# A change to a kernel

A Trainium2 kernel in raw Bass. Each change is traced through the code before it is run; then its result is given, and at the end why.

## The inputs

From the reference program:

~~~python
kernel_name = 'mk_recurrent_d1_jaxref_r8_b58ba0'
_drawn_inputs = setup_inputs
def setup_inputs(seed: int=0):
    np.random.seed(seed)
    _w = jnp.asarray
    def _L0_attn_setup():
        import jax, jax.numpy as jnp
        import numpy as np
        EMBED_DIM = 256
        NUM_HEADS = 32
        HEAD_DIM = EMBED_DIM // NUM_HEADS
        BATCH = 2
        SEQ_LEN = 256
        key = jax.random.key(seed)
        ks = jax.random.split(key, 5)
        scale = 1.0 / np.sqrt(EMBED_DIM)
        x = jax.random.normal(ks[0], (BATCH, SEQ_LEN, EMBED_DIM), dtype=jnp.float32)
        Wq = jax.random.normal(ks[1], (EMBED_DIM, EMBED_DIM), dtype=jnp.float32) * scale
        Wk = jax.random.normal(ks[2], (EMBED_DIM, EMBED_DIM), dtype=jnp.float32) * scale
        Wv = jax.random.normal(ks[3], (EMBED_DIM, EMBED_DIM), dtype=jnp.float32) * scale
        Wo = jax.random.normal(ks[4], (EMBED_DIM, EMBED_DIM), dtype=jnp.float32) * scale
        return {'x': x, 'Wq': Wq, 'Wk': Wk, 'Wv': Wv, 'Wo': Wo}
    _L0_attn_in = _L0_attn_setup()
    def _L0_ffn_setup():
        import jax, jax.numpy as jnp
        import numpy as np
        N_GROUP = 8
        TOPK_GROUP = 3
        TOP_K = 6
        ROUTED_SCALE = 1.0
        key = jax.random.key(seed)
        ks = jax.random.split(key, 8)
        B, S, H, I, E = (2, 256, 256, 128, 32)
        SI = 2 * I
        s = 0.02
        return {'hidden_states': jax.random.normal(ks[0], (B, S, H), jnp.float32), 'gate_weight': jax.random.normal(ks[1], (E, H), jnp.float32) * s, 'w1': jax.random.normal(ks[2], (E, I, H), jnp.float32) * s, 'w2': jax.random.normal(ks[3], (E, H, I), jnp.float32) * s, 'w3': jax.random.normal(ks[4], (E, I, H), jnp.float32) * s, 'sw1': jax.random.normal(ks[5], (SI, H), jnp.float32) * s, 'sw2': jax.random.normal(ks[6], (H, SI), jnp.float32) * s, 'sw3': jax.random.normal(ks[7], (SI, H), jnp.float32) * s}
    _L0_ffn_in = _L0_ffn_setup()
    _d = {'L0_attn_x': _L0_attn_in['x'], 'L0_attn_Wq': _L0_attn_in['Wq'], 'L0_attn_Wk': _L0_attn_in['Wk'], 'L0_attn_Wv': _L0_attn_in['Wv'], 'L0_attn_Wo': _L0_attn_in['Wo'], 'L0_ffn_gate_weight': _L0_ffn_in['gate_weight'], 'L0_ffn_w1': _L0_ffn_in['w1'], 'L0_ffn_w2': _L0_ffn_in['w2'], 'L0_ffn_w3': _L0_ffn_in['w3'], 'L0_ffn_sw1': _L0_ffn_in['sw1'], 'L0_ffn_sw2': _L0_ffn_in['sw2'], 'L0_ffn_sw3': _L0_ffn_in['sw3']}
    _x0 = _d['L0_attn_x']
    _d['L0_attn_x'] = jax.random.normal(jax.random.fold_in(jax.random.key(seed), 1), (8, 512, 256), dtype=_x0.dtype)
    del _x0
    return _d
def setup_inputs(seed=0):
    import zlib
    import numpy as np
    out = dict(_drawn_inputs(seed))
    spreads = {}
    factors = {'L0_attn_Wq': 7.196,
     'L0_attn_Wk': 7.267,
     'L0_attn_Wv': 7.167,
     'L0_attn_Wo': 7.189,
     'L0_ffn_gate_weight': 8.0,
     'L0_ffn_w1': 8.0,
     'L0_ffn_w2': 8.0,
     'L0_ffn_w3': 8.0,
     'L0_ffn_sw1': 7.606,
     'L0_ffn_sw2': 7.551,
     'L0_ffn_sw3': 7.53}
    for name, (base, spread) in spreads.items():
        noise = np.random.default_rng([zlib.crc32(name.encode()), seed]).standard_normal(out[name].shape)
        drawn = base * np.exp(spread * noise) if base else spread * noise
        out[name] = jnp.asarray(drawn.astype(out[name].dtype))
    for name, factor in factors.items():
        out[name] = (out[name] * factor).astype(out[name].dtype)
    return out
~~~

## The kernel

This version passes the check below. Parts that the changes do not touch are left out, as marked.

~~~python
from contextlib import ExitStack
import numpy as np
import concourse.bass as bass
from concourse import mybir
ALU = mybir.AluOpType
ACT = mybir.ActivationFunctionType
F32 = mybir.dt.float32
BF16 = mybir.dt.bfloat16
F16 = mybir.dt.float16
I32 = mybir.dt.int32
AX_X = mybir.AxisListType.X
P = 128
B, S, H = 8, 512, 256
T = B * S
TILES = T // P
TB = S // P
HC = H // P
E, I, SI = 32, 128, 256
GROUPS, TOP_GROUPS, TOP_K = 8, 3, 6
PER_GROUP = E // GROUPS
# ... lines 21 to 27 stand in the diff
ROW = H + EXTRA
C_WEIGHT, C_TOKEN, C_SLOT = H, H + E, H + E + 1
LAST_RING = 4
WEXP = HC * 2 * I + H
# ... lines 32 to 47 stand in the diff
    if not item.static:
        eng.sem_inc(waited, 1)
def rolled(eng, total, unroll, peel, body):
    for c in range(peel):
        body(Item(0, c, unroll))
# ... lines 53 to 71 stand in the diff
    loop_to = (total - most) // unroll * unroll
    for s in range(-most, loop_from):
        step(0, s)
# ... lines 75 to 81 stand in the diff
    with ExitStack() as ctx:
        def sb(name, shape, dt=F32):
            return ctx.enter_context(nc.sbuf_tensor(name, shape, dt))
        def sem(name):
            return ctx.enter_context(nc.semaphore(name))
# ... lines 87 to 90 left out
        acc_d = [nc.dram_tensor(f"acc{k}_d", [T + P, H], F32).ap() for k in range(ACCS)]
# ... lines 92 to 95 left out
        s_all = sb("s_all", [P, TILES * H])
# ... lines 97 to 102 left out
        def chunks(v, c=HC):
            return v.rearrange("p (c n) -> p c n", c=c)
        disp, xn, xnT = zip(*[(chunks(carve(TB * ROW), TB), chunks(carve(TB * H), TB), chunks(carve(HC * S)))
                              for _ in range(2)])
        raw_last = early[:, 0:EB * WEXP]
# ... lines 108 to 111 left out
        pad = sb("pad", [P, ROW])
        ident = sb("ident", [P, P])
        tri = sb("tri", [P, P], BF16)
        ones = sb("ones", [P, P], BF16)
        work = sb("work", [P, 9 * 512 + 2 * 1024])
        def part(at, n, c=None):
            return chunks(work[:, at:at + n], c) if c else work[:, at:at + n]
        g_s, a_s, p_s, r_s, m_s = (part(512 * k, 512, HC) for k in range(5))
        silu_s = [part(2560 + 512 * k, 512) for k in range(2)]
        hT_s = part(3584, 1024, HC)
# ... lines 122 to 132 stand in the diff
        gs, ggt, geq, gpref, gsel = (carve(gfull) for _ in range(5))
        expd = shifted
        cnt_et, inc_et, pos, wts = gt, eq, pref, scores
        sel16 = sb("sel16", [P, full], BF16)
        restart = sb("restart", [P, full])
# ... lines 138 to 153 left out
        w_off, w_col, w_row = tables
# ... lines 155 to 157 left out
        def last(k):
            return w_all[:, k * TB * H:(k + 1) * TB * H]
        accs_l = [[last((ACCS + 2) * k + n) for k in range(LAST_RING)] for n in range(ACCS)]
        g_l, o_l = ([last((ACCS + 2) * k + ACCS + n) for k in range(LAST_RING)] for n in range(2))
        ps = ctx.enter_context(nc.psum_tensor("ps", [P, 8, 512], F32))
        s_waited_dve, s_waited_pool, s_waited_sp = (sem(f"s_waited_{e}") for e in ("dve", "pool", "sp"))
        s_const = sem("s_const")
# ... lines 165 to 170 stand in the diff
        s_stats = sem("s_stats")
        s_ln = sem("s_ln")
        s_var = sem("s_var")
        s_std = sem("s_std")
# ... lines 175 to 183 left out
        s_sel = sem("s_sel")
        s_cnt = sem("s_cnt")
        s_pos = sem("s_pos")
# ... lines 187 to 192 left out
        s_g_ps, s_a_ps, s_s_ps, s_r_ps, s_m_ps = (sem(f"s_{n}_ps") for n in "gasrm")
        s_g, s_a, s_p, s_r, s_m = (sem(f"s_{n}") for n in "gaprm")
        s_ab_ps = sem("s_ab_ps")
        s_silu = sem("s_silu")
# ... lines 197 to 199 left out
        s_at_ps = sem("s_at_ps")
        s_at = sem("s_at")
# ... lines 202 to 206 left out
        s_zero = sem("s_zero")
# ... lines 208 to 210 left out
        s_ehThi, s_ehT, s_ey = (sem(n) for n in ("s_ehThi", "s_ehT", "s_ey"))
        s_add = sems("s_add", SLOT_RING)
# ... lines 213 to 215 left out
        s_out = sems("s_out", LAST_RING)
        def weights_of(b, low):
            return w16[:, bass.ds(b.n * (EB * 2 * WEXP), EB * 2 * WEXP)].rearrange(
                "p (e c) -> p e c", e=EB)[:, :, low * WEXP:(low + 1) * WEXP]
        def raw_weights(b, last):
            v = raw_last if last else w_all[:, bass.ds((b.n + 1) * (EB * WEXP), EB * WEXP)]
            return v.rearrange("p (e c) -> p e c", e=EB)
        block = ctx.enter_context(nc.Block())
        ENG = mybir.EngineType
        @block.sync
        def _(sp):
            for b in range(B):
                sp.dma_start(s_all[:, b * TB * H:(b + 1) * TB * H].rearrange("p (t c) -> p t c", c=H),
                             x_b[b]).then_inc(s_x[b], 16)
            def rows(b):
                sp.wait_ge(s_xn, b.n * TB + TB)
                settle(sp, s_waited_sp, b)
                if b.behind(2):
                    sp.wait_ge(s_disp[b.slot], b.rounds(16 * TB * TOP_K))
                sp.dma_start(disp[b.slot][:, :, 0:H], xn[b.slot]).then_inc(s_rows[b.slot], 16)
# ... lines 236 to 242 stand in the diff
                    sp.dma_start(table_d[k].rearrange("(c p) -> p c", p=P), table[:, k, :]).then_inc(s_table_d, 16)
            sp.wait_ge(s_table_d, 48)
            for k in range(3):
                sp.dma_start(tables[k][:, 1:1 + 2 * P], table_d[k:k + 1, :]).then_inc(s_tables, 16)
            sp.wait_ge(s_tables, 48)
            for k in range(2):
                sp.wait_ge(s_disp[k], 16 * TOP_K * TILES // 2)
            sp.wait_ge(s_pads, 32)
            sp.wait_ge(s_at, 2 * B)
            for k in range(2):
                sp.wait_ge(s_acc0[k], 16 * (B // 2))
            def load_slots(t, row):
# ... lines 255 to 269 stand in the diff
                for dst, src in zip(accs_l, acc_b):
                    sp.dma_start(dst[b.slot].rearrange("p (t c) -> p t c", c=H), src[b.n]).then_inc(s_fin[b.slot], 16)
            def store_out(b):
                sp.wait_ge(s_o, b.n + 1)
                sp.dma_start(out_b[b.n], o_l[b.slot].rearrange("p (t c) -> p t c", c=H)).then_inc(s_out[b.slot], 16)
            for c in range(LAST_RING):
                load_last(Item(0, c, LAST_RING))
            for c in range(B - LAST_RING):
                sp.wait_ge(s_gate, c + 1)
# ... lines 279 to 282 left out
            for k in range(LAST_RING):
                sp.wait_ge(s_out[k], 16 * (B // LAST_RING))
        @block.gpsimd
        def _(pool):
            pool.memset(ident[:], 0.0).then_inc(s_const, 1)
            pool.memset(pad[:], 0.0).then_inc(s_const, 1)
            pool.memset(tri[:], 1.0).then_inc(s_const, 1)
            pool.memset(ones[:], 1.0).then_inc(s_const, 1)
# ... lines 291 to 298 left out
            pool.affine_select(out=ident[:], in_=ident[:], compare_op=ALU.not_equal, fill=1.0,
                               base=0, pattern=[[-1, P]], channel_multiplier=1).then_inc(s_const, 1)
            pool.iota(pad[:, C_TOKEN:C_TOKEN + 1].bitcast(I32), pattern=[[0, 1]], base=T, channel_multiplier=1).then_inc(s_const, 1)
            pool.affine_select(out=tri[:], in_=tri[:], compare_op=ALU.is_gt, fill=0.0,
                               base=0, pattern=[[1, P]], channel_multiplier=-1).then_inc(s_const, 1)
            for r, n in ((restart, E), (restart4, TB), (restart8, GROUPS)):
                pool.memset(r[:].rearrange("p (t e) -> p t e", e=n)[:, :, 0:1], 0.0).then_inc(s_const, 1)
            def scatter_rows(b):
                pool.wait_ge(s_rows[b.slot], b.rounds(16) + 16)
                pool.wait_ge(s_extra, b.n + 1)
                settle(pool, s_waited_pool, b)
                for t in range(TB):
                    for k in range(TOP_K):
                        at = disp[b.slot][:, t, C_SLOT + k:C_SLOT + k + 1].bitcast(I32)
                        pool.indirect_dma_start(slots_d[:, :], bass.IndirectOffsetOnAxis(ap=at, axis=0),
                                                disp[b.slot][:, t, :], None, bounds_check=SLOTS - 1,
                                                oob_is_err=False).then_inc(s_disp[b.slot], 16)
            rolled(pool, B, 2, 0, scatter_rows)
            pool.wait_ge(s_zero, 16 * ACCS)
            def add_rows(t):
                if t.behind(ACCS):
                    pool.wait_ge(s_add[(t.slot - ACCS) % SLOT_RING], t.rounds(16, back=ACCS) + 16)
                pool.wait_ge(s_ey, t.n + 1)
# ... lines 322 to 328 stand in the diff
                pool.wait_ge(s_gate, b.n + 1)
                pool.tensor_tensor(g_l[b.slot], g_l[b.slot], s_all[:, bass.ds(b.n * (TB * H), TB * H)],
                                   ALU.mult).then_inc(s_sg, 1)
            rolled(pool, B, LAST_RING, 0, gate)
        @block.scalar
        def _(act):
# ... lines 335 to 338 left out
            def root(b):
                act.wait_ge(s_var, b.n + 1)
                act.activation(std[:], var[:], ACT.Sqrt).then_inc(s_std, 1)
            def turned(b):
                for n in range(2):
# ... lines 344 to 370 stand in the diff
                    act.wait_ge(s_y_ps, b.n * 2 + n + 1)
                    act.activation(y_s[b.slot][:, 2 * n:2 * n + 2, :],
                                   ps[:, 6 + n, :].rearrange("p (t c) -> p t c", c=H), ACT.Copy).then_inc(s_y, 1)
                act.wait_ge(s_r_ps, b.n + 1)
# ... lines 375 to 404 stand in the diff
                    act.wait_ge(s_eab_ps, t.n - 1)
                act.wait_ge(s_eT_ps, t.n + 1)
                act.activation(xT[t.slot % 2][:, 0], chunks(ps[:, t.slot % 2, 0:H]), ACT.Copy, scale=X_UP).then_inc(s_eThi, 1)
            def silu(t):
                if t.behind(2):
                    act.wait_ge(s_eh, t.n - 1)
                act.wait_ge(s_eab_ps, t.n + 1)
                act.activation(silu_e[t.slot % 2], ps[:, 2 + t.slot % 2, 0:I], ACT.Silu,
                               scale=1.0 / (X_UP * W_UP)).then_inc(s_esilu, 1)
            def turned_hidden(t):
                act.wait_ge(s_ehT_ps, t.n + 1)
                if t.behind(2):
                    act.wait_ge(s_ey_ps, t.n - 1)
# ... lines 418 to 427 stand in the diff
            def gate(b):
                act.wait_ge(s_sum, b.n * (ACCS - 1) + ACCS - 1)
                if b.behind(LAST_RING):
                    act.wait_ge(s_o, b.n - LAST_RING + 1)
                act.activation(g_l[b.slot], accs_l[0][b.slot], ACT.Silu).then_inc(s_gate, 1)
            rolled(act, B, LAST_RING, LAST_RING, gate)
        @block.tensor
        def _(pe):
            pe.wait_ge(s_const, 18)
            pe.wait_ge(s_gw, 16)
# ... lines 438 to 445 stand in the diff
                                              xn[b.slot][:, 2 * n + t, c * P:(c + 1) * P], ident[:])
                    mm.then_inc(s_xt_ps, 1)
                if b.behind(1):
                    pe.wait_ge(s_h, b.n * HC - 1)
                for t in range(TB):
                    if t % 2 == 0:
                        pe.wait_ge(s_xt, b.n * 2 + t // 2 + 1)
                    for c in range(HC):
# ... lines 454 to 459 stand in the diff
                        mm = pe.matmul(ps[:, bank, m * H:(m + 1) * H], lhs[:, k, m * P:(m + 1) * P], rhs[:, k, :],
                                       start=(k == 0), stop=(k == HC - 1))
                mm.then_inc(done, 1)
            def shared_up(b, m):
# ... lines 464 to 467 left out
                mm.then_inc(s_ab_ps, 1)
            def by_tile(b, bank, lhs, rhs, done):
                for n in range(2):
                    for t in range(2):
                        for k in range(HC):
                            at = (2 * n + t) * P
# ... lines 474 to 476 left out
            def batch(b, more=True):
                xb = xn[b.slot]
                if b.behind(1):
                    pe.wait_ge(s_m, b.n)
                for m in range(HC):
                    for t in range(TB):
                        mm = pe.matmul(ps[:, 0, m * H:(m + 1) * H], xb[:, t, m * P:(m + 1) * P], xb[:, t, :],
# ... lines 484 to 525 stand in the diff
            pe.wait_ge(s_wlo, B)
            pe.wait_ge(s_at, 2 * B)
            pe.wait_ge(s_y, 2 * B)
            def turn_rows(t):
                pe.wait_ge(s_slot[t.slot], t.rounds(16) + 16)
# ... lines 531 to 563 left out
        def _(dve):
            LN_STEPS = 8
            LINKS = 36
            def normal(b, var_done=None):
                base = b.n * LN_STEPS
                xb = s_all[:, bass.ds(b.n * (TB * H), TB * H)]
                for t in range(TB):
                    dve.bn_stats(stats[:, t, :], s_all[:, bass.ds(b.n * (TB * H) + t * H, H)]).then_inc(s_stats, 1)
                dve.wait_ge(s_stats, b.n * TB + TB)
                settle(dve, s_waited_dve, b)
                for t in range(TB):
                    ins = dve.bn_aggr(mv[:, t, :], stats[:, t, :])
                ins.then_inc(s_ln, 1)
                dve.wait_ge(s_ln, base + 1)
                dve.tensor_scalar(var[:], mv[:, :, 1], EPS, None, ALU.add).then_inc(s_var, 1)
            def normal_end(b):
                base = b.n * LN_STEPS
                dve.wait_ge(s_std, b.n + 1)
                dve.reciprocal(rough[:], std[:]).then_inc(s_ln, 1)
                dve.wait_ge(s_ln, base + 2)
                dve.tensor_tensor(newt[:], rough[:], rough[:], ALU.mult).then_inc(s_ln, 1)
                dve.wait_ge(s_ln, base + 3)
                dve.tensor_tensor(newt[:], newt[:], var[:], ALU.mult).then_inc(s_ln, 1)
                dve.wait_ge(s_ln, base + 4)
                dve.tensor_scalar(newt[:], newt[:], -0.5, 1.5, ALU.mult, ALU.add).then_inc(s_ln, 1)
                dve.wait_ge(s_ln, base + 5)
                dve.tensor_tensor(rstd[:], rough[:], newt[:], ALU.mult).then_inc(s_ln, 3)
                dve.wait_ge(s_ln, base + LN_STEPS)
                if b.behind(2):
                    dve.wait_ge(s_rows[b.slot], b.rounds(16))
                    dve.wait_ge(s_g_ps, b.n - 1)
                for t in range(TB):
                    dve.tensor_scalar(xn[b.slot][:, t, :], s_all[:, bass.ds(b.n * (TB * H) + t * H, H)],
                                      mv[:, t, 0:1], rstd[:, t:t + 1], ALU.subtract, ALU.mult).then_inc(s_xn, 1)
            links = {"n": 0, "b": None}
            def then(ins):
                links["n"] += 1
                ins.then_inc(s_chain, 1)
                dve.wait_ge(s_chain, links["b"].n * LINKS + links["n"])
            def by(v, n):
                return v.rearrange("p (t e) -> p t e", e=n)
            def spread(v, n):
                return v.unsqueeze(2).to_broadcast([P, v.shape[1], n])
            def choose(vals, n, k, above, same, prefix, chosen, again):
                settle(dve, s_waited_dve, links["b"])
                for t in range(TB):
                    ins = dve.max(top8[:, t, :], vals[:, t * n:(t + 1) * n])
# ... lines 611 to 619 left out
            def route(b):
                links["n"], links["b"] = 0, b
                dve.wait_ge(s_lg, b.n + 1)
                then(dve.tensor_reduce(row1[:], by(logits, E), AX_X, ALU.max))
                dve.tensor_tensor(by(shifted, E), by(logits, E), spread(row1[:], E), ALU.subtract).then_inc(s_shift, 1)
                dve.wait_ge(s_exp, b.n + 1)
                then(dve.tensor_reduce(row2[:], by(expd, E), AX_X, ALU.add))
                then(dve.reciprocal(row3[:], row2[:]))
                then(dve.tensor_tensor(by(scores, E), by(expd, E), spread(row3[:], E), ALU.mult))
                then(dve.tensor_reduce(gs, scores.rearrange("p (n g) -> p n g", g=PER_GROUP), AX_X, ALU.max))
                choose(gs, GROUPS, TOP_GROUPS, ggt, geq, gpref, gsel, restart8[:])
                then(dve.tensor_tensor(masked.rearrange("p (n g) -> p n g", g=PER_GROUP),
                                       scores.rearrange("p (n g) -> p n g", g=PER_GROUP),
                                       gsel.unsqueeze(2).to_broadcast([P, gfull, PER_GROUP]), ALU.mult))
                choose(masked, E, TOP_K, gt, eq, pref, sel, restart[:])
                dve.tensor_copy(sel16[:], sel).then_inc(s_sel, 1)
# ... lines 636 to 647 stand in the diff
                then(dve.tensor_tensor(pos, pos, sel, ALU.mult))
                settle(dve, s_waited_dve, b)
                for t in range(TB):
                    ins = dve.max(top8[:, t, :], pos[:, t * E:(t + 1) * E])
                then(ins)
                if b.behind(2):
                    dve.wait_ge(s_disp[b.slot], b.rounds(16 * TB * TOP_K))
# ... lines 655 to 662 left out
                ins = dve.tensor_tensor(d[:, :, C_WEIGHT:C_WEIGHT + E], by(wts, E), spread(row3[:], E), ALU.mult)
                ins.then_inc(s_extra, 1)
# ... lines 665 to 667 left out
            def hidden(b, m):
                dve.wait_ge(s_silu, b.n * HC + m + 1)
                dve.tensor_tensor(hT_s[:, m, :], silu_s[m], ps[:, 5 + 2 * m, :], ALU.mult).then_inc(s_h, 1)
            def low_weights(b, last):
                dve.wait_ge(s_whi, b.n + 1)
# ... lines 673 to 685 stand in the diff
                dve.wait_ge(s_mx, b.n + 1)
                dve.tensor_scalar(nmx[:], mx[:], -SCALE, None, ALU.mult).then_inc(s_nmx, 1)
                dve.wait_ge(s_ex, b.n * HC + HC)
                dve.reciprocal(rinv[:], rsum[:]).then_inc(s_ri, 1)
# ... lines 690 to 706 stand in the diff
                then(dve.tensor_tensor(used[:], first[:], used[:], ALU.subtract))
                then(dve.tensor_scalar(padded_i[:], used[:], float(P - 1), None, ALU.add))
                then(dve.tensor_scalar(padded_i[:], padded_i[:], -P, None, ALU.bitwise_and))
                then(dve.tensor_copy(padded[:], padded_i[:]))
                then(dve.tensor_tensor_scan(ends[:], padded[:], padded[:], 0.0, ALU.add, ALU.bypass))
                then(dve.scalar_tensor_tensor(shift[:], first[:], -1.0, ends[:], ALU.add, ALU.subtract))
                then(dve.tensor_scalar(ends[:], ends[:], 1.0 / P, None, ALU.mult))
                dve.memset(jump[:, E - 1:E], float(SLOTS))
                then(dve.tensor_tensor(jump[:, 0:E - 1], shift[:, 1:E], shift[:, 0:E - 1], ALU.subtract))
                for c in range(2):
                    ins = dve.tensor_scalar(pairs[:, c, :], ends[:], tile_f[:, c:c + 1], None, ALU.is_le)
                then(ins)
                dve.tensor_reduce(expert[:], pairs[:], AX_X, ALU.add)
                then(dve.tensor_tensor(jumps[:], pairs[:], jump[:].unsqueeze(1).to_broadcast([P, 2, E]), ALU.mult))
                then(dve.tensor_reduce(begin[:], jumps[:], AX_X, ALU.add))
                then(dve.scalar_tensor_tensor(begin[:], tile_f[:], float(P), begin[:], ALU.mult, ALU.add))
                then(dve.tensor_scalar(begin[:], begin[:], shift[:, 0:1], None, ALU.add))
                then(dve.tensor_scalar(expert[:], expert[:], float(E - 1), None, ALU.min))
# ... lines 725 to 748 stand in the diff
                                         ALU.mult, ALU.subtract).then_inc(s_eT, 1)
            def hidden_rows(t):
                dve.wait_ge(s_esilu, t.n + 1)
                if t.behind(2):
                    dve.wait_ge(s_ehT_ps, t.n - 1)
                dve.scalar_tensor_tensor(h_e[t.slot % 2], ps[:, 2 + t.slot % 2, I:2 * I], 1.0 / (X_UP * W_UP),
                                         silu_e[t.slot % 2], ALU.mult, ALU.mult).then_inc(s_eh, 1)
# ... lines 756 to 761 left out
            def sum_y(b):
                dve.wait_ge(s_fin[b.slot], b.rounds(16 * ACCS) + 16 * ACCS)
                a = [v[b.slot] for v in accs_l]
                for k in range(1, ACCS):
                    dve.tensor_tensor(a[0], a[0], a[k], ALU.add).then_inc(s_sum, 1)
                    if k < ACCS - 1:
                        dve.wait_ge(s_sum, b.n * (ACCS - 1) + k)
# ... lines 769 to 804 left out
~~~

## The check

Each version is built for the chip and then run in the instruction-level simulator with its race detector on. The run must end, and the outputs must be finite and agree with the reference within bounds. A version can fail by a data race, a semaphore race, a deadlock, NaN or inf, wrong values, a read of memory that it has not written, or a refusal by the build. The simulator fills memory that was never written with NaN and refuses most reads of bytes that still belong to an earlier tile. The race detector takes semaphore waits and drains, with what follows from them, as order. Queue order serves between TensorE's matmuls and transposes, except in the row-tile case below; on another engine it does not order a compute instruction's write after an earlier compute instruction's read, whatever the distance. It also counts as data races, when nothing orders them, two engines on one PSUM bank and 32-partition quadrant, reads included; two matmuls from different row tiles of one tiling mode into one bank and quadrant; and two Pool instructions in which different Q7 cores both read or both write the same 16 partitions, the cores being counted from each operand's start partition. A wait on an engine's compute instruction covers its earlier compute instructions. Most reads of SBUF or PSUM bytes last written under another tensor's name are refused, padding included.

## Change 1, to the kernel above

~~~diff
--- before.py
+++ after.py
@@ -21,7 +21,6 @@
 HEAD_DIM = 8
 SCALE = 1.0 / float(np.sqrt(HEAD_DIM))
 EPS = 1e-5
-SLOT_TILES = T * TOP_K // P + E
 REGION = P + T
 SLOTS = E * REGION + P
 EXTRA = 48
@@ -32,16 +31,18 @@
 EB = E // B
 X_UP, W_UP = 256.0, 64.0
 PARTS = ((0, 0), (0, 1), (1, 0))
-SLOT_RING = 8
-ACCS = 2
+SLOT_RING = 12
+OUT_RING = 6
+ACCS = 3
+SLOT_TILES = -(-(T * TOP_K // P + E) // SLOT_RING) * SLOT_RING
 class Item:
-    def __init__(self, base, c, unroll):
-        self.base, self.c, self.unroll = base, c, unroll
-        self.n = base + c
-        self.static = isinstance(base, int)
+    def __init__(self, round, c, unroll):
+        self.round, self.c, self.unroll = round, c, unroll
+        self.static = isinstance(round, int)
+        self.n = round * unroll + c
         self.slot = c % unroll
     def rounds(self, each, back=0):
-        return self.base * (each // self.unroll) + each * ((self.c - back) // self.unroll)
+        return self.round * each + each * ((self.c - back) // self.unroll)
     def behind(self, k):
         return not self.static or self.n >= k
 def settle(eng, waited, item):
@@ -53,19 +54,19 @@
     if peel < total:
         with eng.Fori(peel // unroll, total // unroll) as r:
             for c in range(unroll):
-                body(Item(r * unroll, c, unroll))
+                body(Item(r, c, unroll))
 def registers(nc, engine, table, at, n, most):
     return nc.values_load_multi_w_load_instructions(
         table[0:1, bass.ds(at + 1, n)], engines=[engine], min_val=0, max_val=most,
         skip_runtime_bounds_check_because="the tables' entries are bounded where they are computed")[1]
-def skewed(eng, total, stages, numbers=None, loop_from=2 * SLOT_RING, unroll=SLOT_RING):
+def skewed(eng, total, stages, numbers=None, loop_from=SLOT_RING, unroll=SLOT_RING):
     most = max(lead for _, lead in stages)
     least = min(lead for _, lead in stages)
-    def step(base, c, loaded=None):
+    def step(round, c, loaded=None):
         for stage, lead in stages:
-            if isinstance(base, int) and not 0 <= c + lead < total:
+            if isinstance(round, int) and not 0 <= c + lead < total:
                 continue
-            item = Item(base, c + lead, unroll)
+            item = Item(round, c + lead, unroll)
             if numbers:
                 item.number = loaded[c + lead - least] if loaded else lambda n=item.n: numbers(n, 1)[0]
             stage(item)
@@ -75,7 +76,7 @@
     with eng.Fori(loop_from // unroll, loop_to // unroll) as r:
         loaded = [lambda v=v: v for v in numbers(r * unroll + least, unroll + most - least)] if numbers else None
         for c in range(unroll):
-            step(r * unroll, c, loaded)
+            step(r, c, loaded)
     for s in range(loop_to, total - least):
         step(0, s)
 def gated_attention_moe(nc, x, wq, wk, wvT, wo, gwT, wexp, sw13T, sw2T, out):
@@ -122,11 +123,15 @@
         y_s = [part(4608 + 1024 * k, 1024, TB) for k in range(2)]
         mx, nmx, rsum, rinv = (sb(n, [P, HC]) for n in ("mx", "nmx", "rsum", "rinv"))
         slot = part(0, SLOT_RING * ROW, SLOT_RING)
-        xT = [part(2432 + 256 * k, 256).bitcast(F16).rearrange("p (s c n) -> p s c n", s=2, c=HC) for k in range(2)]
-        silu_e = [part(2944 + 128 * k, 128) for k in range(2)]
-        h_e = [part(3200 + 128 * k, 128) for k in range(2)]
-        hT_e = [chunks(part(3456 + 128 * k, 128).bitcast(F16), 2) for k in range(2)]
-        y_e = part(3712, SLOT_RING * H, SLOT_RING)
+        at = SLOT_RING * ROW
+        xT = [part(at + H * k, H).bitcast(F16).rearrange("p (s c n) -> p s c n", s=2, c=HC) for k in range(2)]
+        at += 2 * H
+        silu_e, h_e = ([part(at + (2 * n + k) * I, I) for k in range(2)] for n in range(2))
+        at += 4 * I
+        hT_e = [chunks(part(at + I * k, I).bitcast(F16), 2) for k in range(2)]
+        at += 2 * I
+        y_e = part(at, OUT_RING * H, OUT_RING)
+        assert at + OUT_RING * H <= work.shape[1]
         w16 = w_all[:].bitcast(F16)
         full, gfull = TB * E, TB * GROUPS
         logits, shifted, scores, masked, gt, eq, pref, sel = (carve(full) for _ in range(8))
@@ -165,6 +170,7 @@
         s_w = sem("s_w")
         s_gw = sem("s_gw")
         s_wexp = sem("s_wexp")
+        s_wlast = sem("s_wlast")
         s_whi = sem("s_whi")
         s_wlo = sem("s_wlo")
         s_x = sems("s_x", B)
@@ -236,7 +242,7 @@
             rolled(sp, B, 2, 2, rows)
             sp.wait_ge(s_disp[0], 16 * TOP_K * TILES // 2)
             sp.wait_ge(s_at, 2 * (B - 1))
-            sp.dma_start(raw_last, wexp[:, (B - 1) * EB * WEXP:]).then_inc(s_wexp, 16)
+            sp.dma_start(raw_last, wexp[:, (B - 1) * EB * WEXP:]).then_inc(s_wlast, 16)
             sp.wait_ge(s_table, 1)
             with nc.allow_non_contiguous_dma(reason="three small tables"):
                 for k in range(3):
@@ -255,15 +261,15 @@
                 if t.behind(SLOT_RING):
                     sp.wait_ge(s_add[t.slot], t.rounds(16))
                 sp.dma_start(slot[:, t.slot, :], slots_d[bass.ds(row, P), :]).then_inc(s_slot[t.slot], 16)
-            def round_of_slots(base):
-                for c, row in enumerate(registers(nc, ENG.SP, w_row, base, SLOT_RING, SLOTS - P)):
-                    load_slots(Item(base, c, SLOT_RING), row)
+            def round_of_slots(r):
+                for c, row in enumerate(registers(nc, ENG.SP, w_row, r * SLOT_RING, SLOT_RING, SLOTS - P)):
+                    load_slots(Item(r, c, SLOT_RING), row)
             round_of_slots(0)
             sp.wait_ge(s_wlo, B)
             sp.dma_start(x_last.rearrange("p (b t c) -> p b t c", t=TB, c=H),
                          x.rearrange("(b t p) c -> p b t c", t=TB, p=P)).then_inc(s_xl, 16)
             with sp.Fori(1, SLOT_TILES // SLOT_RING) as r:
-                round_of_slots(r * SLOT_RING)
+                round_of_slots(r)
             for k in range(SLOT_RING):
                 sp.wait_ge(s_add[k], 16 * (SLOT_TILES // SLOT_RING))
             def load_last(b):
@@ -322,7 +328,7 @@
                 settle(pool, s_waited_pool, t)
                 to = slot[:, t.slot, C_TOKEN:C_TOKEN + 1].bitcast(I32)
                 pool.indirect_dma_start(acc_d[t.slot % ACCS][:, :], bass.IndirectOffsetOnAxis(ap=to, axis=0),
-                                        y_e[:, t.slot, :], None, bounds_check=T + P - 1, oob_is_err=False,
+                                        y_e[:, t.slot % OUT_RING, :], None, bounds_check=T + P - 1, oob_is_err=False,
                                         compute_op=ALU.add).then_inc(s_add[t.slot], 16)
             rolled(pool, SLOT_TILES, SLOT_RING, SLOT_RING, add_rows)
             def gate(b):
@@ -344,27 +350,43 @@
                     act.wait_ge(s_xt_ps, b.n * 2 + n + 1)
                     act.activation(xnT[b.slot][:, :, 2 * n * P:(2 * n + 2) * P].rearrange("p c (t n) -> p t c n", t=2),
                                    ps[:, 2 + n, :].rearrange("p (t c n) -> p t c n", t=2, c=HC), ACT.Copy).then_inc(s_xt, 1)
+            def gate_scores(b):
                 act.wait_ge(s_lg_ps, b.n + 1)
                 if b.behind(1):
                     act.wait_ge(s_shift, b.n)
                 act.activation(logits, ps[:, 4, 0:full], ACT.Copy).then_inc(s_lg, 1)
-            def batch(b, last=False, normal=True):
                 act.wait_ge(s_shift, b.n + 1)
                 act.activation(expd, shifted, ACT.Exp).then_inc(s_exp, 1)
+            def high_weights(b, last):
+                if last:
+                    act.wait_ge(s_wlast, 16)
+                else:
+                    act.wait_ge(s_wexp, b.n * 16 + 16)
+                if b.behind(1):
+                    act.wait_ge(s_wlo, b.n)
+                act.activation(weights_of(b, 0), raw_weights(b, last), ACT.Copy, scale=W_UP).then_inc(s_whi, 1)
+            def batch(b, normal=True, last=False):
                 if not last:
                     act.dma_start(w_all[:, bass.ds((b.n + 1) * (EB * WEXP), EB * WEXP)],
                                   wexp[:, bass.ds(b.n * (EB * WEXP), EB * WEXP)]).then_inc(s_wexp, 16)
                 act.wait_ge(s_g_ps, b.n + 1)
                 act.activation(g_s, chunks(ps[:, 0, :]), ACT.Copy).then_inc(s_g, 1)
-                for m in range(HC):
-                    act.wait_ge(s_ab_ps, b.n * HC + m + 1)
-                    act.activation(silu_s[m], ps[:, 4 + 2 * m, :], ACT.Silu).then_inc(s_silu, 1)
+                act.wait_ge(s_ab_ps, b.n * HC + 1)
+                act.activation(silu_s[0], ps[:, 4, :], ACT.Silu).then_inc(s_silu, 1)
+                act.wait_ge(s_a_ps, b.n + 1)
+                act.activation(a_s, chunks(ps[:, 1, :]), ACT.Copy).then_inc(s_a, 1)
+                act.wait_ge(s_ab_ps, b.n * HC + 2)
+                act.activation(silu_s[1], ps[:, 6, :], ACT.Silu).then_inc(s_silu, 1)
                 if not last:
-                    turned(Item(b.base, b.c + 1, 2))
+                    turned(Item(b.round, b.c + 1, 2))
                 act.wait_ge(s_nmx, b.n + 1)
                 for c in range(HC):
                     act.activation(p_s[:, c, :], ps[:, 0, c * H:(c + 1) * H], ACT.Exp, bias=nmx[:, c:c + 1],
                                    scale=SCALE, accum_out=rsum[:, c:c + 1]).then_inc(s_ex, 1)
+                if last:
+                    high_weights(b, last)
+                else:
+                    gate_scores(Item(b.round, b.c + 1, 2))
                 for n in range(2):
                     if n == 0 and b.behind(2):
                         act.wait_ge(s_acc0[b.slot], b.rounds(16))
@@ -375,30 +397,37 @@
                 act.activation(r_s, chunks(ps[:, 1, :]), ACT.Copy).then_inc(s_r, 1)
                 act.wait_ge(s_y, b.n * 2 + 2)
                 act.dma_start(acc_b[0][b.n], y_s[b.slot]).then_inc(s_acc0[b.slot], 16)
+                act.wait_ge(s_m_ps, b.n + 1)
+                act.activation(m_s, chunks(ps[:, 0, :]), ACT.Copy).then_inc(s_m, 1)
+                for n in range(2):
+                    act.wait_ge(s_at_ps, b.n * 2 + n + 1)
+                    act.activation(s_all[:, bass.ds(b.n * (TB * H) + n * 2 * H, 2 * H)], ps[:, 2 + n, :], ACT.Copy).then_inc(s_at, 1)
                 if normal:
-                    root(Item(b.base, b.c + 2, 2))
-                act.wait_ge(s_wexp, b.n * 16 + 16)
-                if b.behind(1):
-                    act.wait_ge(s_wlo, b.n)
-                act.activation(weights_of(b, 0), raw_weights(b, last), ACT.Copy, scale=W_UP).then_inc(s_whi, 1)
+                    root(Item(b.round, b.c + 2, 2))
+                if not last:
+                    high_weights(b, last)
             root(Item(0, 0, 2))
+            turned(Item(0, 0, 2))
+            gate_scores(Item(0, 0, 2))
             root(Item(0, 1, 2))
-            turned(Item(0, 0, 2))
             act.wait_ge(s_const, 18)
             act.dma_start(acc_d[0][T:, :], pad[:, 0:H]).then_inc(s_zero, 16)
             act.dma_start(slots_d[E * REGION:, :], pad[:]).then_inc(s_pads, 16)
+            def zeros(a):
+                act.dma_start(a.rearrange("(t p) c -> p t c", p=P),
+                              pad[:, 0:H].unsqueeze(1).to_broadcast([P, TILES + 1, H])).then_inc(s_zero, 16)
             batch(Item(0, 0, 2))
             act.dma_start(slots_d[0:E * REGION, :].rearrange("(e r) c -> r e c", r=REGION)[0:P],
                           pad[:].unsqueeze(1).to_broadcast([P, E, ROW])).then_inc(s_pads, 16)
             batch(Item(0, 1, 2))
-            for a in acc_d[1:]:
-                act.dma_start(a.rearrange("(t p) c -> p t c", p=P),
-                              pad[:, 0:H].unsqueeze(1).to_broadcast([P, TILES + 1, H])).then_inc(s_zero, 16)
+            zeros(acc_d[1])
             with act.Fori(1, (B - 2) // 2) as r:
                 for c in range(2):
-                    batch(Item(r * 2, c, 2))
+                    batch(Item(r, c, 2))
+            for a in acc_d[2:]:
+                zeros(a)
             batch(Item(0, B - 2, 2), normal=False)
-            batch(Item(0, B - 1, 2), last=True, normal=False)
+            batch(Item(0, B - 1, 2), normal=False, last=True)
             act.wait_ge(s_tables, 48)
             def high_rows(t):
                 if t.behind(2):
@@ -418,10 +447,10 @@
                 act.activation(hT_e[t.slot % 2][:, 0], ps[:, 4 + t.slot % 2, 0:P], ACT.Copy).then_inc(s_ehThi, 1)
             def weigh(t):
                 column = t.number()
-                if t.behind(SLOT_RING):
-                    act.wait_ge(s_add[t.slot], t.rounds(16))
+                if t.behind(OUT_RING):
+                    act.wait_ge(s_add[(t.slot - OUT_RING) % SLOT_RING], t.rounds(16, back=OUT_RING) + 16)
                 act.wait_ge(s_ey_ps, t.n + 1)
-                act.activation(y_e[:, t.slot, :], ps[:, 6 + t.slot % 2, 0:H], ACT.Copy,
+                act.activation(y_e[:, t.slot % OUT_RING, :], ps[:, 6 + t.slot % 2, 0:H], ACT.Copy,
                                scale=slot[:, t.slot, bass.ds(column + C_WEIGHT, 1)]).then_inc(s_ey, 1)
             skewed(act, SLOT_TILES, [(high_rows, 2), (silu, 1), (turned_hidden, 0), (weigh, -1)],
                    lambda at, n: registers(nc, ENG.Activation, w_col, at, n, E - 1))
@@ -438,8 +467,8 @@
             def turn(b):
                 for n in range(2):
                     pe.wait_ge(s_xn, b.n * TB + 2 * n + 2)
-                    if n == 1 and b.behind(1):
-                        pe.wait_ge(s_pos, b.n)
+                    if n == 0 and b.behind(2):
+                        pe.wait_ge(s_at, b.n * 2 - 2)
                     for t in range(2):
                         for c in range(HC):
                             mm = pe.transpose(ps[:, 2 + n, (t * HC + c) * P:(t * HC + c + 1) * P],
@@ -454,6 +483,10 @@
                         mm = pe.matmul(ps[:, 4, t * E:(t + 1) * E], xnT[b.slot][:, c, t * P:(t + 1) * P],
                                        g_w[:, c, :], start=(c == 0), stop=(c == HC - 1))
                 mm.then_inc(s_lg_ps, 1)
+            def count(b):
+                pe.wait_ge(s_sel, b.n + 1)
+                pe.matmul(ps[:, 5, 0:full], ones[:], sel16[:], start=True, stop=True)
+                pe.matmul(ps[:, 5, full:2 * full], tri[:], sel16[:], start=True, stop=True).then_inc(s_cnt, 1)
             def product(bank, lhs, rhs, done):
                 for m in range(HC):
                     for k in range(HC):
@@ -484,42 +517,41 @@
                                        start=(t == 0), stop=(t == TB - 1))
                 mm.then_inc(s_g_ps, 1)
                 pe.wait_ge(s_lg, b.n + 1)
+                pe.wait_ge(s_pos, b.n + 1)
                 shared_up(b, 0)
                 pe.wait_ge(s_g, b.n + 1)
                 if b.behind(1):
                     pe.wait_ge(s_r, b.n)
                 product(1, g_s, w_k, s_a_ps)
-                pe.wait_ge(s_sel, b.n + 1)
-                if b.behind(1):
-                    pe.wait_ge(s_at, b.n * 2)
-                pe.matmul(ps[:, 3, 0:full], ones[:], sel16[:], start=True, stop=True)
-                pe.matmul(ps[:, 3, full:2 * full], tri[:], sel16[:], start=True, stop=True).then_inc(s_cnt, 1)
                 if b.behind(1):
                     pe.wait_ge(s_y, b.n * 2)
                 shared_up(b, 1)
                 pe.wait_ge(s_a, b.n + 1)
                 product(0, w_q, a_s, s_s_ps)
                 if more:
-                    turn(Item(b.base, b.c + 1, 2))
+                    turn(Item(b.round, b.c + 1, 2))
                 pe.wait_ge(s_h, b.n * HC + HC)
                 by_tile(b, 6, hT_s, sw2, s_y_ps)
                 pe.wait_ge(s_p, b.n * HC + HC)
                 product(1, p_s, w_o, s_r_ps)
                 pe.wait_ge(s_r, b.n + 1)
                 product(0, w_vT, r_s, s_m_ps)
+                if more:
+                    count(Item(b.round, b.c + 1, 2))
                 pe.wait_ge(s_m, b.n + 1)
                 if more:
                     pe.wait_ge(s_xt, b.n * 2 + 4)
                 else:
-                    pe.wait_ge(s_pos, b.n + 1)
+                    pe.wait_ge(s_at, b.n * 2)
                 by_tile(b, 2, xnT[b.slot], m_s, s_at_ps)
             turn(Item(0, 0, 2))
+            count(Item(0, 0, 2))
             pe.wait_ge(s_w, 16 * 6)
             batch(Item(0, 0, 2))
             batch(Item(0, 1, 2))
             with pe.Fori(1, (B - 2) // 2) as r:
                 for c in range(2):
-                    batch(Item(r * 2, c, 2))
+                    batch(Item(r, c, 2))
             batch(Item(0, B - 2, 2))
             batch(Item(0, B - 1, 2), more=False)
             pe.wait_ge(s_tables, 48)
@@ -636,12 +668,12 @@
             def place(b):
                 et = "p (e t) -> p e t"
                 dve.wait_ge(s_cnt, b.n + 1)
-                then(dve.tensor_copy(cnt_et.rearrange("p (e t) -> p t e", t=TB), by(ps[:, 3, 0:full], E)))
+                then(dve.tensor_copy(cnt_et.rearrange("p (e t) -> p t e", t=TB), by(ps[:, 5, 0:full], E)))
                 then(dve.tensor_tensor_scan(inc_et, restart4[:], cnt_et, 0.0, ALU.mult, ALU.add))
                 then(dve.tensor_tensor(cnt_et, inc_et, cnt_et, ALU.subtract))
                 then(dve.tensor_tensor(cnt_et.rearrange(et, t=TB), cnt_et.rearrange(et, t=TB), spread(first[:], TB), ALU.add))
                 dve.tensor_tensor(first[:], first[:], inc_et.rearrange(et, t=TB)[:, :, TB - 1], ALU.add)
-                ins = dve.tensor_tensor(by(pos, E), by(ps[:, 3, full:2 * full], E),
+                ins = dve.tensor_tensor(by(pos, E), by(ps[:, 5, full:2 * full], E),
                                         cnt_et.rearrange("p (e t) -> p t e", t=TB), ALU.add)
                 ins.then_inc(s_pos, 1)
                 dve.wait_ge(s_pos, b.n + 1)
@@ -673,13 +705,7 @@
                 dve.scalar_tensor_tensor(weights_of(b, 1), raw_weights(b, last), W_UP, weights_of(b, 0),
                                          ALU.mult, ALU.subtract).then_inc(s_wlo, 1)
             def batch(b, more=True, last=False):
-                route(b)
                 hidden(b, 0)
-                dve.wait_ge(s_a_ps, b.n + 1)
-                dve.tensor_copy(a_s, chunks(ps[:, 1, :])).then_inc(s_a, 1)
-                place(b)
-                if last:
-                    slot_tiles()
                 hidden(b, 1)
                 dve.wait_ge(s_s_ps, b.n + 1)
                 dve.tensor_reduce(mx[:], chunks(ps[:, 0, :]), AX_X, ALU.max).then_inc(s_mx, 1)
@@ -690,17 +716,15 @@
                 dve.wait_ge(s_ri, b.n + 1)
                 for c in range(HC):
                     dve.tensor_scalar(p_s[:, c, :], p_s[:, c, :], rinv[:, c:c + 1], None, ALU.mult).then_inc(s_p, 1)
+                if not last:
+                    route(Item(b.round, b.c + 1, 2))
+                    place(Item(b.round, b.c + 1, 2))
                 if more:
-                    normal(Item(b.base, b.c + 2, 2))
-                dve.wait_ge(s_m_ps, b.n + 1)
-                dve.tensor_copy(m_s, chunks(ps[:, 0, :])).then_inc(s_m, 1)
-                if more:
-                    normal_end(Item(b.base, b.c + 2, 2))
-                if not last:
-                    low_weights(b, False)
-                for n in range(2):
-                    dve.wait_ge(s_at_ps, b.n * 2 + n + 1)
-                    dve.tensor_copy(s_all[:, bass.ds(b.n * (TB * H) + n * 2 * H, 2 * H)], ps[:, 2 + n, :]).then_inc(s_at, 1)
+                    normal(Item(b.round, b.c + 2, 2))
+                    normal_end(Item(b.round, b.c + 2, 2))
+                elif not last:
+                    slot_tiles()
+                low_weights(b, last)
             def slot_tiles():
                 links["n"], links["b"] = 0, Item(0, B, 2)
                 then(dve.tensor_copy(used[:], first_i[:]))
@@ -725,24 +749,27 @@
                 dve.tensor_scalar(table[:, 0, :], expert[:], float(2 * WEXP), None, ALU.mult)
                 dve.tensor_copy(table[:, 1, :], expert[:])
                 dve.tensor_scalar(table[:, 2, :], begin[:], float(SLOTS - P), None, ALU.min).then_inc(s_table, 1)
-            for c in range(2):
-                dve.wait_ge(s_x[c], 16)
-                normal(Item(0, c, 2))
-                normal_end(Item(0, c, 2))
-            for c in range(2, B):
-                dve.wait_ge(s_x[c], 16)
+            dve.wait_ge(s_x[0], 16)
+            normal(Item(0, 0, 2))
+            normal_end(Item(0, 0, 2))
             dve.wait_ge(s_const, 18)
             dve.tensor_copy(tile_f[:], tile_i[:])
             dve.tensor_copy(token[:], token_i[:])
             dve.tensor_copy(first[:], first_i[:])
+            route(Item(0, 0, 2))
+            place(Item(0, 0, 2))
+            dve.wait_ge(s_x[1], 16)
+            normal(Item(0, 1, 2))
+            normal_end(Item(0, 1, 2))
+            for c in range(2, B):
+                dve.wait_ge(s_x[c], 16)
             batch(Item(0, 0, 2))
             batch(Item(0, 1, 2))
             with dve.Fori(1, (B - 2) // 2) as r:
                 for c in range(2):
-                    batch(Item(r * 2, c, 2))
+                    batch(Item(r, c, 2))
             batch(Item(0, B - 2, 2), more=False)
             batch(Item(0, B - 1, 2), more=False, last=True)
-            low_weights(Item(0, B - 1, 2), True)
             def low_rows(t):
                 dve.wait_ge(s_eThi, t.n + 1)
                 dve.scalar_tensor_tensor(xT[t.slot % 2][:, 1], chunks(ps[:, t.slot % 2, 0:H]), X_UP, xT[t.slot % 2][:, 0],
~~~

### Trace

1. Hunks in order.
 - SLOT_TILES is rounded up to the ring. SLOT_RING 8→12, OUT_RING=6, ACCS 2→3. Item takes a round; `rolled` and `skewed` follow, with `loop_from` one ring.
 - `work` is recarved for slot, xT, silu_e, h_e, hT_e, y_e.
 - New semaphore `s_wlast` for the raw_last load.
 - SP slot rounds take `r`. Pool adds read `y_e[t.slot % OUT_RING]`.
 - Scalar: `gate_scores` and `high_weights` are split out; a_s, m_s and the s_all copies move in from Vector; zeros for acc 1 and 2; `weigh` waits on s_add six back.
 - PE: `turn` waits s_at; count moves from bank 3 to bank 5, before the batch that uses it.
 - Vector: route/place run one batch ahead; slot_tiles in batch 6; new prologue.

2. Space in `work`: 9*512+2*1024 = 6656 columns. ROW = 256+48 = 304. slot 12*304 = 3648; xT to 4160; silu_e and h_e to 4672; hT_e to 4928; y_e 6*256 to 6464. The assert holds. The generator for `silu_e, h_e` is unpacked before `at` moves on.

3. Tile count: 4096*6/128+32 = 224, rounded to 19*12 = 228. Tables hold 256 entries. For tiles past the last, every `is_le` holds, so the jump of SLOTS is included, `begin` clips to SLOTS-P and the expert to 31. Those rows are the pad rows stored at `slots_d[E * REGION:]`: zero weights, tokens T and up. They add zeros to spare rows.

4. Item and skewed. Does a lead of -1 break the rounds? Round r, c=-1: n=12r-1, slot 11, rounds = 16r+16*(-1) = 16(r-1). Right. c=13: slot 1, 16(r+1). Right. Scalar loop: most 2, least -1, loop_to = 226//12*12 = 216, rounds 1 to 17. The smallest n in the loop is 11, so unconditional `behind(6)` and `behind(2)` are true. Loaded numbers are 15, first index 12r-1, offset by the table's +1. Static tail: c up to 228, weigh reaches n=227.

5. y_e ring: weigh t waits `s_add[(t.slot - 6) % 12]` at rounds(back=6)+16. t=6: slot 0, 16. n=12r-1: slot 5, floor(-7/12) = -1, value 16r, which is tile 12r-7's count. 12%6 = 0, so weigh and add agree on the slot. Pool add t waits three back: t=3 needs s_add[0]≥16; t=12r needs s_add[9]≥16r. 12%3 = 0, so the accumulator rotation agrees. A slot's reload waits on its own s_add, after the weight read and the index read.

6. Three accumulators. s_zero: acc0 tail, acc1, acc2 = 48 = 16*ACCS. s_fin: three loads of 16 per slot, wait 48 per round. sum_y raises s_sum by 2 per batch with a wait between; gate waits 2n+2. `last` reaches 5*4*1024 = 20480 columns of w_all, while raw weights for batch 6 end at column 8*3072 = 24576. It fits.

7. Banks 2 and 3. turn(b+1) waits s_at≥2b, so at(b-1) is evacuated. For item 1 no wait is needed: turn(0) waited s_xt for both halves. at(b) waits s_xt≥2b+4, the evacuation of turn(b+1). The last batch waits s_at≥14 instead. Scalar copies bank 2 while PE fills bank 3: different banks.

8. Banks 4 and 5. Logits of b+1 wait s_h≥2(b+1)-1 = 2b+1, and hidden(b,0) followed silu 0, so bank 4 is free. count(b+1) writes bank 5 after PE waited s_h≥2b+2, so hidden's read is over. shared_up(b+1,0) waits s_lg and s_pos≥b+2, after both reads by place. sel16 is rewritten only after place waited s_cnt. PSUM ordering closes here.

9. Moved copies. a_s on Scalar waits s_a_ps, which lies on PE after scores(b-1), its last reader; the Trainium skill states matmuls start and complete in program order. m_s waits s_m_ps, after at(b-1). Bank 0: mx on Vector, then s_nmx, then Exp; m waits s_r. s_all(b): its Vector readers finished before s_xn, which PE waited on long before at(b). Pool's gate waits s_gate, on Scalar after these writes.

10. Is there a cycle? Batch b: G, shared 0, Scalar silu 0, A, Scalar a_s, shared 1, silu 1, scores, turn(b+1), turned(b+1). Vector does hidden 0 and 1, then mx; Exp; p_s; route(b+1) with gate_scores(b+1), whose shift wait needs only p_s done. Then y, r, m, count(b+1) after s_sel, place. normal(b+2) gives s_var; Scalar reaches root after at, which needs nothing later from Vector. high_weights waits s_wlo≥b, from the previous Vector batch; low_weights follows. It advances.

11. Start: Vector normal(0), Scalar root(0), normal_end(0), turn(0), turned(0), gate_scores(0), route(0), count(0), place(0), normal(1), root(1). Lists agree. mv and stats reuse: normal waits s_stats, covering earlier Vector reads. `first`, `token` and `tile_f` are read after chained waits.

12. End: batch 5 does route(6) and normal(7); batch 6 does route(7), place(7), slot_tiles with n=8 in the chain, after place(7) as its base of 8*36 expects. s_wlast waits s_disp[0] and s_at≥14, both complete without batch 7. Batch 7's high_weights waits that and s_wlo≥7. s_wexp now gets 7 increments, each waited alone. x_last's load waits s_wlo = 8 after s_at = 16. The overlay of y_s by h_e, hT_e and y_e follows the slot loads, which wait s_acc0.

13. xn[slot] rewrite by normal_end(b+2) waits s_rows and s_g_ps≥b+1; xnT rewrite by turned(b+2) follows transposes issued after at(b). rinv's rewrite follows later chained Vector waits. Each closes.

14. Open: the register allotment for 15 loaded values per engine; the Trainium skill does not give a limit. Some buffer carvings are in left-out lines, so an alias of slot_tiles' buffers cannot be excluded.

15. No fault follows from the printed lines. The riskiest new access is count(b+1) into bank 5, closed by `pe.wait_ge(s_h, b.n * HC + HC)` before it and `pe.wait_ge(s_pos, b.n + 1)` after it. The forecast is a pass.

Verdict before the run: it passes the check (chance of passing: 80 in 100).

### Result

The version passed the check.

## Why change 1 passed

A near version failed with a data race:

~~~text
RaceCondition: Single-core race (core 0)
WRITE(work) without proper synchronization with prior op READ(work) that updates s_add6 to 16, but this WRITE only waited on s_add6 >= 0. The prior op is SDMA packets on SWDGE queue 0 (qPoolDynamic) engines 0,1,2,3,4,5,6,7,8,9,10,11,12,13,14,15 (#198 on engine 0).
Prior Instruction I-523 :  PL DMACopy out=[dt.float32@acc0_d_set:[[256, 4224], [1, 256]]] in=[dt.float32@work_set+3712:[[6656, 128], [1, 256]], dt.int32@work_set+2112:[[6656, 128], [1, 1]], R[Pool_val_4223_521]] queue=qPoolDynamic mode=Copy oob_is_err=False cce_op=AluOpType.add single_packet=False ant_dge_precooked=False  update:S[s_add6]+=16
[cut]
~~~

From that version to this one (the hunks that bear on the fault; 14 others are left out):

~~~diff
--- before.py
+++ after.py
@@ -36,19 +36,12 @@
 ACCS = 3
 SLOT_TILES = -(-(T * TOP_K // P + E) // SLOT_RING) * SLOT_RING
-LAST_RING = 4
-WEXP = HC * 2 * I + H
-EB = E // B
-X_UP, W_UP = 256.0, 64.0
-PARTS = ((0, 0), (0, 1), (1, 0))
-SLOT_RING = 8
-ACCS = 2
 class Item:
-    def __init__(self, base, c, unroll):
-        self.base, self.c, self.unroll = base, c, unroll
-        self.n = base + c
-        self.static = isinstance(base, int)
+    def __init__(self, round, c, unroll):
+        self.round, self.c, self.unroll = round, c, unroll
+        self.static = isinstance(round, int)
+        self.n = round * unroll + c
         self.slot = c % unroll
     def rounds(self, each, back=0):
-        return self.base * (each // self.unroll) + each * ((self.c - back) // self.unroll)
+        return self.round * each + each * ((self.c - back) // self.unroll)
     def behind(self, k):
         return not self.static or self.n >= k
~~~

The place that could most easily have broken is the output ring. `y_e` has `OUT_RING` = 6 slots indexed by `t.slot % OUT_RING`, while `t.slot` repeats every `SLOT_RING`. The guard in `weigh` names the tile six back, `s_add[(t.slot - OUT_RING) % SLOT_RING]`. It names the slot's last reader only if `SLOT_RING` is a multiple of 6. Here `SLOT_RING = 12`, so tile 12 writes slot 0 and waits for tile 6, which read slot 0.

The near version kept the older block after the new constants, so `SLOT_RING = 8` and `ACCS = 2` won while `OUT_RING` stayed 6. Then `y_e` starts at 8·304 + 512 + 512 + 256 = 3712. The message's read at `work_set+3712` is therefore `y_e` slot 0. Its index at 2112 = 6·304 + 288 is tile slot 6, and it updates `s_add6` to 16: tile 6's add. Tile 8 has slot 0 and writes `y_e` slot 0 again, but waits on `s_add[2]`, tile 2. The message does not print the write; tile 8's `weigh` is the likely one.

The rule comes from the code and the message: a compute write into a ring reused under another ring's index must be ordered after the slot's last reader, by waits or drains with what follows from them. The lines that prevent the fault are the removed duplicate constants. The `Item` rewrite serves 12, since `16 // 12` is 1; with 8 the old form counted correctly.

The trace in hindsight. The forecast was right. Step 5 decided it: it ran the six-back wait for t=6 and n=12r-1 and checked 12%6 = 0, the divisibility that the near version lacks (8%6 = 2). The reason it gave is not right: weigh and add of one tile both use `t.slot % OUT_RING` and agree at any length. What the divisibility gives is that the tile six back used the same `y_e` slot. Step 4 checked the new round arithmetic, and step 2's 6464 of 6656 columns recounts. Step 11 is wrong about `stats`: the `bn_stats` writes come before the wait on `s_stats`, and it is the previous `dve.wait_ge(s_ln, base + 1)` that covers the earlier reads of `stats`; the wait on `s_stats` covers `mv` only. The reuse is still ordered, so the forecast stands. The final step named bank 5 as the riskiest access, although the near run shows `y_e` was the closer edge. The pass settles step 14's doubts, registers and left-out carvings, for build and simulator only; a chip run is not run.

To carry over. When a ring is indexed by another ring's slot modulo its own length and its guard counts that length back, check that the outer length is a multiple of the inner, using the constant's last assignment, and that the wait covers the tile that last read the slot.
